# A change to a kernel

A Trainium2 kernel in Tile. Each change is traced through the code before it is run; then its result is given, and at the end why.

## The inputs

The reference program's inputs, by name, type and shape:

~~~text
L0_attn_inputs: float32 [8, 1024, 128]
L0_attn_ln_gamma: float32 [128]
L0_attn_ln_beta: float32 [128]
L0_attn_Wq: float32 [16, 16]
L0_attn_bq: float32 [16]
L0_attn_Wk: float32 [16, 16]
L0_attn_bk: float32 [16]
L0_attn_Wv: float32 [16, 16]
L0_attn_bv: float32 [16]
L0_attn_Wp: float32 [16, 16]
L0_attn_u_bias: float32 [8, 16]
L0_attn_v_bias: float32 [8, 16]
L0_attn_Wo: float32 [128, 128]
L0_attn_bo: float32 [128]
L0_ffn_Wr1: float32 [128, 64]
L0_ffn_br1: float32 [64]
L0_ffn_ln_scale: float32 [64]
L0_ffn_ln_bias: float32 [64]
L0_ffn_Wr2: float32 [64, 8]
L0_ffn_br2: float32 [8]
L0_ffn_W1: float32 [8, 128, 1024]
L0_ffn_b1: float32 [8, 1024]
L0_ffn_W2: float32 [8, 512, 128]
L0_ffn_b2: float32 [8, 128]
~~~

## The kernel

This version passes the check below. Parts that the changes do not touch are left out, as marked.

~~~python
import math
from contextlib import ExitStack
import numpy as np
import concourse.bass as bass
import concourse.bass_types as bass_types
import concourse.tile as tile
from concourse import mybir
from concourse.masks import make_identity
from concourse._compat import with_exitstack
F32 = mybir.dt.float32
BF16 = mybir.dt.bfloat16
I32 = mybir.dt.int32
AF = mybir.ActivationFunctionType
ALU = mybir.AluOpType
AX = mybir.AxisListType
PSUM = bass.MemoryType.PSUM
P = 128
NB, S, D = 8, 1024, 128
H, DH = 8, 16
HG = 4
NG = H // HG
NT = S // P
NTT = NB * NT
QB = 512
NQ = S // QB
TQ = QB // P
NE, FF = 8, 512
NFC = FF // P
DR = 64
BT = 256
HB = BT // P
# ... lines 32 to 43 stand in the diff
def _constants():
    div = np.exp(np.arange(0, D, 2, dtype=np.float32) * np.float32(-math.log(10000.0) / D))
    w = div.astype(np.float64)
    cst = np.zeros((P, C_END))
    tab = np.zeros((NG, P, 3, S))
    tab_u = np.zeros((NG, P, S))
    tab[:, :, 0] = 1.0
    pos = np.arange(S, dtype=np.float64)
    for j in range(HG):
        r = 32 * j
        cst[r + DH:r + 32, C_ONE] = 1.0
        cst[r:r + DH, C_BLK + r:C_BLK + r + 32] = 1.0
    for h in range(H):
# ... lines 57 to 60 left out
        for f in range(DH // 2):
            wf = w[DH // 2 * h + f]
            a, b = DH * h + 2 * f, DH * h + 2 * f + 1
            ra, rb = 32 * j + DH + 2 * f, 32 * j + DH + 2 * f + 1
            base = C_RPAD + 256 * g
            cst[a, base + ra] = cst[b, base + rb] = 1.0
            cst[a, base + P + rb] = cst[b, base + P + ra] = 1.0
            tab[g, [ra, rb], 0] = np.cos(pos * wf)
            tab[g, ra, 1] = np.sin(pos * wf)
            tab[g, rb, 1] = -np.sin(pos * wf)
            tab[g, ra, 2] = np.sin((pos + S - 1) * wf)
            tab[g, rb, 2] = np.cos((pos + S - 1) * wf)
            tab_u[g, ra] = np.sin((pos - 1) * wf)
            tab_u[g, rb] = np.cos((pos - 1) * wf)
# ... lines 75 to 78 left out
    rev = np.tile(NE - np.arange(NE), (P, 1))
    out = {"cst": cst, "tab": tab, "tab_u": tab_u, "lt": np.triu(np.ones((P, P)), 1), "rep": rep, "rev": rev}
    return {k: np.ascontiguousarray(v, dtype=np.float32) for k, v in out.items()}
def _units(qc):
    d0 = qc * TQ
    out = []
    for kt in range(NT):
        if kt >= d0 + TQ:
            out.append(([(1, kt, 0, QB)], [(2, 0, QB - 1, QB)] if kt == d0 + TQ else []))
        elif kt < d0:
            out.append(([(0, kt, 0, QB)], []))
    for i in range(TQ + 1):
        c = i * P
        pieces, cuts = [], []
        if i > 0:
            pieces.append((1, d0 + i - 1, 0, c))
            cuts.append((1, c, max(c - P - 1, 0), c))
        if i < TQ:
            pieces.append((0, d0 + i, c, QB))
            cuts.append((0, c, c, c + P))
        out.append((pieces, cuts))
    return out
@with_exitstack
def kernel_body(ctx: ExitStack, tc: tile.TileContext, a: dict, out: bass.AP):
    nc = tc.nc
    x_v = a["inputs"].rearrange("b (n p) e -> p (b n) e", p=P)
    out_v = out.rearrange("b (n p) e -> p (b n) e", p=P)
    keep = ctx.enter_context(tc.tile_pool(name="keep", bufs=1))
    dram = ctx.enter_context(tc.tile_pool(name="dram", bufs=1, space=bass.MemoryType.DRAM))
# ... lines 108 to 115 stand in the diff
    nc.gpsimd.memset(ones, 1.0)
    wr1_sb = keep.tile([P, DR], F32, name="wr1_sb")
    wr2_sb = keep.tile([DR, NE], F32, name="wr2_sb")
    lns = keep.tile([DR, 2], F32, name="lns")
    lt = keep.tile([P, P], F32, name="lt")
    rev = keep.tile([P, NE], F32, name="rev")
    rows_bc = keep.tile([P, DR + NE], F32, name="rows_bc")
# ... lines 123 to 132 stand in the diff
            nc.vector.tensor_tensor(s, r, r, ALU.mult)
            nc.vector.tensor_tensor(s, s, v, ALU.mult)
            nc.vector.tensor_scalar(s, s, -0.5, 1.5, ALU.mult, ALU.add)
            nc.vector.tensor_tensor(r, r, s, ALU.mult)
    def moments(pool, mv, src, n):
        st = pool.tile([P, 6], F32, name=f"st_{n}", tag="bnst")
        nc.vector.bn_stats(st, src)
# ... lines 140 to 145 stand in the diff
        ps_ms = at.enter_context(tc.tile_pool(name="ps_ms", bufs=1, space=PSUM))
        ps_av = at.enter_context(tc.tile_pool(name="ps_av", bufs=1, space=PSUM))
        def bank(name):
            return ps_ms.tile([P, QB], F32, name=name, tag="ms")
        gb = acst.tile([P, 2], F32, name="gb")
        blk = acst.tile([P, P], F32, name="blk")
        nc.scalar.dma_start(blk, a["cst"][:, C_BLK:C_BLK + P])
        kus = [acst.tile([P, S], F32, name=f"ku{g}") for g in range(NG)]
        identb = acst.tile([P, P], BF16, name="identb")
        make_identity(nc, identb)
        mu = acst.tile([P, P + 1], BF16, name="mu")
        nc.gpsimd.memset(mu, 0.0)
        nc.gpsimd.affine_select(out=mu, in_=mu, compare_op=ALU.is_ge, fill=BIG, base=-2,
                                pattern=[[1, P + 1]], channel_multiplier=-1)
        wide = acst.tile([P, (2 * TQ - 1) * P], F32, name="wide")
        nc.gpsimd.memset(wide, 0.0)
        dg = wide[:, (TQ - 1) * P:TQ * P]
        nc.gpsimd.affine_select(out=dg, in_=dg, compare_op=ALU.is_ge, fill=BIG, base=0,
                                pattern=[[-1, P]], channel_multiplier=1)
# ... lines 165 to 170 stand in the diff
            nc.vector.memset(blkb[32 * j:32 * j + 3, 32 * j:32 * j + 32], 1.0)
        spl = [acst.tile([P, TQ, P], BF16, name=f"spl{k}") for k in range(2)]
        for t in spl:
            nc.vector.memset(t, 0.0)
        wk_p = [acst.tile([P, HG, 32], F32, name=f"wk_p{g}") for g in range(NG)]
        wv_p = [acst.tile([P, HG, 32], F32, name=f"wv_p{g}") for g in range(NG)]
        wo_p = [acst.tile([P, D], F32, name=f"wo_p{g}") for g in range(NG)]
        wc = [acst.tile([P, 2, P], F32, name=f"wc{g}") for g in range(NG)]
        bias = [acst.tile([P, 4], F32, name=f"bias{g}") for g in range(NG)]
        with tc.tile_pool(name="setup", bufs=1) as sp:
            cst = sp.tile([P, C_BLK], F32, name="cst")
            nc.scalar.dma_start(cst, a["cst"][:, 0:C_BLK])
            small = sp.tile([DH, 4, DH], F32, name="small")
            for i, n in enumerate(("Wq", "Wk", "Wv", "Wp")):
                nc.scalar.dma_start(small[:, i, :], a[n])
            sb = sp.tile([DH, 3], F32, name="sb")
            for i, n in enumerate(("bq", "bk", "bv")):
                nc.scalar.dma_start(sb[:, i:i + 1], a[n].rearrange("(p o) -> p o", o=1))
            rep = sp.tile([DH, P], F32, name="rep")
            nc.scalar.dma_start(rep, a["rep"])
            uv = sp.tile([P, 2], F32, name="uv")
# ... lines 192 to 195 left out
            row = sp.tile([1, DR + NE], F32, name="row")
            nc.scalar.dma_start(row[:, 0:DR], a["br1"].rearrange("(o p) -> o p", o=1))
            nc.scalar.dma_start(row[:, DR:], a["br2"].rearrange("(o p) -> o p", o=1))
            for g in range(NG):
                nc.vector.memset(wo_p[g], 0.0)
                for j in range(HG):
                    h = HG * g + j
                    nc.scalar.dma_start(wo_p[g][32 * j:32 * j + DH, :], a["Wo"][DH * h:DH * h + DH, :])
                nc.scalar.dma_start(kus[g], a["tab_u"][g])
            nc.scalar.dma_start(wo_p[0][DH:DH + 1, :], a["bo"].rearrange("(o p) -> o p", o=1))
            nc.gpsimd.dma_start(wr1_sb, a["Wr1"])
            nc.gpsimd.dma_start(wr2_sb, a["Wr2"])
            for i, n in enumerate(("ln_scale", "ln_bias")):
# ... lines 209 to 214 stand in the diff
            rp = sp.tile([P, 67], F32, name="rp")
            nc.vector.tensor_copy(rp, pr[:, 0:67])
            pb = bank("pb")
            nc.tensor.matmul(pb[:, 0:DR + NE], lhsT=ones[0:1, :], rhs=row, start=True, stop=True)
            nc.vector.tensor_copy(rows_bc, pb[:, 0:DR + NE])
            def blocks(dst, i, h0, n):
                nc.vector.tensor_tensor(
                    dst,
                    rp[:, DH * i:DH * i + DH].unsqueeze(1).to_broadcast([P, n, DH]),
                    cst[:, C_BM + h0:C_BM + h0 + n].unsqueeze(2).to_broadcast([P, n, DH]),
                    ALU.mult,
                )
            wq_p = [sp.tile([P, HG, 32], F32, name=f"wq_p{g}") for g in range(NG)]
# ... lines 228 to 231 left out
            wq_b = sp.tile([P, H, DH], F32, name="wq_b")
            blocks(wq_b, 0, 0, H)
            wp_b = sp.tile([P, H, DH], F32, name="wp_b")
            blocks(wp_b, 3, 0, H)
            pt = bank("pt")
            nc.tensor.transpose(pt[:, 0:P], wq_b.rearrange("p h d -> p (h d)"), ident)
            wqT = sp.tile([P, P], F32, name="wqT")
            nc.vector.tensor_copy(wqT, pt[:, 0:P])
            bcol = sp.tile([P, 2], F32, name="bcol")
            nc.vector.tensor_tensor(bcol, uv, rp[:, 64:65].to_broadcast([P, 2]), ALU.add)
            for g in range(NG):
                ppad = cst[:, C_PPAD + P * g:C_PPAD + P * g + P]
                pg = bank(f"pg{g}")
                nc.tensor.matmul(pg[:, 0:2 * P], lhsT=wp_b.rearrange("p h d -> p (h d)"),
                                 rhs=cst[:, C_RPAD + 256 * g:C_RPAD + 256 * g + 256], start=True, stop=True)
                gm = sp.tile([P, 2, P], F32, name=f"gm{g}")
                nc.vector.tensor_copy(gm.rearrange("p k c -> p (k c)"), pg[:, 0:2 * P])
                pm = bank(f"pm{g}")
                nc.tensor.matmul(pm[:, 0:2 * P], lhsT=wqT, rhs=gm.rearrange("p k c -> p (k c)"), start=True, stop=True)
                nc.vector.tensor_copy(wc[g].rearrange("p k c -> p (k c)"), pm[:, 0:2 * P])
                nc.vector.tensor_tensor(wc[g][:, 0, :], wc[g][:, 0, :], wq_p[g].rearrange("p j c -> p (j c)"), ALU.add)
                pc = bank(f"pc{g}")
                for k in range(2):
                    nc.tensor.matmul(pc[:, k:k + 1], lhsT=gm[:, k, :], rhs=bcol[:, 1:2], start=True, stop=(k == 1))
                    if k == 0:
                        nc.tensor.matmul(pc[:, k:k + 1], lhsT=ppad, rhs=bcol[:, 0:1], start=False, stop=True)
# ... lines 258 to 278 stand in the diff
        blocks_ = [(b, g, qc) for b in range(NB) for g in range(NG) for qc in range(NQ)]
        units = [_units(qc) for qc in range(NQ)]
        NU = len(units[0])
        a_units = [("own", TQ - 1)] + [("oth", t) for t in range(TQ)] + [("dia", 0)] + [("own", t) for t in range(TQ - 1)]
        def flat(t):
# ... lines 284 to 289 stand in the diff
            yield "free"
            xts[b] = xt = ap1.tile([P, S], F32, name=f"xT{b}", tag="xT")
            for hf in range(NQ):
                pt = bank(f"xt{b}_{hf}")
                for n in range(TQ):
                    nc.tensor.transpose(pt[:, n * P:(n + 1) * P], xn[:, hf * TQ + n, :], ident)
                nc.scalar.activation(xt[:, hf * QB:(hf + 1) * QB], pt, AF.Identity, bias=gb[:, 1:2], scale=gb[:, 0:1])
                yield
        def keys(b, g, s):
            u, xt, ku, bs = f"{b}_{g}", xts[b], kus[g], bias[g]
            tbs = []
            for hf in range(NQ):
                tb = ap2.tile([P, 3, QB], F32, name=f"tb{u}_{hf}", tag="tb")
                nc.sync.dma_start(tb, a["tab"][g][:, :, hf * QB:hf * QB + QB])
                tbs.append(tb)
            z = ap2.tile([P, S + 1], F32, name=f"z{u}", tag="z")
            zu = ap2.tile([P, S], F32, name=f"zu{u}", tag="zu")
            kl = ap2.tile([P, S + 1], F32, name=f"kl{u}", tag="kl")
            s.update(zs=(z, zu), ks=(kl, ku))
            for t in (z, kl):
                nc.vector.memset(t[:, S:S + 1], 0.0)
            yield "free"
            for hf in range(NQ):
                c, tb = slice(hf * QB, hf * QB + QB), tbs[hf]
                ts = []
                for k in range(2):
                    pq = bank(f"pq{u}_{hf}_{k}")
                    nc.tensor.matmul(pq, lhsT=wc[g][:, k, :], rhs=xt[:, c], start=True, stop=True)
                    t = ap1.tile([P, QB], F32, name=f"t{k}{u}_{hf}", tag=f"t{k}")
                    nc.vector.scalar_tensor_tensor(t, pq, bs[:, k:k + 1], tb[:, k, :], ALU.add, ALU.mult)
                    ts.append(t)
                    if k == 0:
                        yield
                nc.gpsimd.tensor_tensor(z[:, c], ts[0], ts[1], ALU.add)
                yield
                pk = bank(f"pk{u}_{hf}")
                nc.tensor.matmul(pk, lhsT=flat(wk_p[g]), rhs=xt[:, c], start=True, stop=True)
                nc.scalar.activation(kl[:, c], pk, AF.Identity, bias=bs[:, 2:3])
                nc.gpsimd.tensor_tensor(kl[:, c], kl[:, c], tb[:, 2, :], ALU.add)
                if hf == 0:
                    yield
            for j in range(HG):
                r, e = 32 * j, 32 * j + DH
                nc.sync.dma_start(ku[r:e, :], kl[r:e, 0:S])
                nc.sync.dma_start(zu[r:e, :], z[r:e, 0:S])
                nc.sync.dma_start(zu[e:r + 32, :], z[e:r + 32, 1:S + 1])
            yield
        def values(b, g, s):
# ... lines 338 to 347 left out
            for hf in range(NQ):
                pt = bank(f"vt{u}_{hf}")
# ... lines 350 to 354 left out
        def band(n):
            b, g, qc = blocks_[n]
# ... lines 357 to 367 left out
            pt = bank(f"pbt{n}").rearrange("p (t c) -> p t c", c=P)
# ... lines 369 to 376 left out
        def pieces_a(n, k):
            qc = blocks_[n][2]
# ... lines 379 to 386 left out
        def pieces_b(n, k):
            qc = blocks_[n][2]
            return [(up, kt * P, qc * QB + c0, c1 - c0, c0) for up, kt, c0, c1 in units[qc][k][0]]
        def products(work):
            lists = []
            for j, ps, (n, k), byq, begun, more in work:
                b, g, qc = blocks_[n]
# ... lines 394 to 399 left out
            for i in range(max(len(l) for l in lists)):
                for l in lists:
                    if i < len(l):
                        j, ps, lhs, rhs, l0, r0, w, c0, first, final = l[i]
# ... lines 404 to 435 left out
        def cut(n, k):
            px = pxs[n, k]
            for up, c, lo, hi in units[blocks_[n][2]][k][1]:
# ... lines 439 to 441 left out
                elif up:
                    nc.gpsimd.affine_select(out=w, in_=w, compare_op=ALU.is_ge, fill=0.0, base=c - P - 2 - lo,
                                            pattern=[[0, HG], [-1, hi - lo]], channel_multiplier=1)
                else:
                    nc.gpsimd.affine_select(out=w, in_=w, compare_op=ALU.is_ge, fill=0.0, base=0,
                                            pattern=[[0, HG], [1, hi - lo]], channel_multiplier=-1)
        def shifts(n):
# ... lines 449 to 458 left out
            pt = ps_ms.tile([P, QB], BF16, name=f"mt{n}", tag="ms")
# ... lines 460 to 463 left out
            yield
        def weigh(n, k):
            b, g, qc = blocks_[n]
            va, px = state[b, g]["va"], pxs.pop((n, k))
            if k == 0:
                avs[n] = ps_av.tile([P, QB], F32, name=f"av{n}", tag="av")
            for up, kt, c0, c1 in units[qc][k][0]:
# ... lines 471 to 473 left out
        def beside(n):
            b, g, qc = blocks_[n]
            q0 = qc * QB
            pm = bank(f"pm{n}")
            nc.tensor.matmul(pm, lhsT=blkb, rhs=mts[n], start=True, stop=True)
            eb = ap2.tile([P, QB], F32, name=f"eb{n}", tag="eb")
            nc.vector.tensor_tensor(eb, pm, bands.pop(n)[0], ALU.add)
            nc.scalar.activation(eb, eb, AF.Exp)
            nc.gpsimd.tensor_tensor(eb, eb, state[b, g]["vt"][:, q0 + 1:q0 + 1 + QB], ALU.mult)
            ebs[n] = eb
            yield
        def close(n):
            b, g, qc = blocks_[n]
            cx = ap1.tile([P, QB], F32, name=f"cx{n}", tag="cx")
            nc.vector.tensor_tensor(cx, avs.pop(n), ebs.pop(n), ALU.add)
            yield
            pn = bank(f"pn{n}").rearrange("p (t c) -> p t c", c=P)
            for t in range(TQ):
                nc.tensor.transpose(pn[:, t, :], cx[:, t * P:(t + 1) * P], ident)
            rd = ap1.tile([P, TQ, HG], F32, name=f"rd{n}", tag="rd")
            nc.vector.reciprocal(rd, pn.rearrange("p t (j x) -> p t j x", x=32)[:, :, :, DH])
            rx = ap1.tile([P, TQ * HG, 32], F32, name=f"rx{n}", tag="rx")
            nc.gpsimd.tensor_copy(rx, flat(rd).unsqueeze(2).to_broadcast([P, TQ * HG, 32]))
            yield
            pr_ = bank(f"pr{n}")
            for t in range(TQ):
                nc.tensor.transpose(pr_[:, t * P:(t + 1) * P], flat(rx[:, t * HG:(t + 1) * HG, :]), ident)
            nc.vector.tensor_tensor(cx, cx, pr_, ALU.mult)
            yield
            po = bank(f"po{n}").rearrange("p (n e) -> p n e", e=D)
            for t in range(TQ):
                nc.tensor.matmul(po[:, t, :], lhsT=cx[:, t * P:(t + 1) * P], rhs=wo_p[g], start=True, stop=True)
            t0 = b * NT + qc * TQ
            nc.vector.tensor_tensor(xall[:, t0:t0 + TQ, :], po, xall[:, t0:t0 + TQ, :], ALU.add)
            yield
# ... lines 509 to 521 stand in the diff
        for m, (b, g) in enumerate(groups):
            state[b, g] = {}
            t0 = 2 * NU * m
            if m > 0:
                if g == 0:
                    add(t0 - 2 * NU + 3, t0 - 9, 2, prepare, b)
                add(t0 - NU + 2, t0 - 2, 1, keys, b, g, state[b, g])
                add(t0 - NU + 7, t0 + 6, 1, values, b, g, state[b, g])
        for n in range(len(blocks_)):
            t0 = NU * n
            add(t0 + 2, t0 + 6, 3, band, n)
            add(t0 + LAG_B + 2, t0 + LAG_B + 8, 1, beside, n)
        def run(gen):
            for _ in gen:
                pass
        with tc.manual_schedule():
            run(prepare(0))
# ... lines 539 to 546 stand in the diff
                ready = [e for e in live if e[1] <= h]
                if full and len(ready) < 2 and not any(e[0] <= h // 2 for e in ready):
                    return
                ready.sort(key=lambda e: e[0])
                for e in ready:
                    e[1] = h + e[2]
                    did = next(e[3], "end")
                    if did == "end":
                        live.remove(e)
                    if did is None:
                        break
            def now(t, lag):
                return divmod(t - lag, NU) if lag <= t < total + lag else None
            free, soon = [0, 1], [2, 3, 4, 5]
            begun = {}
            for t in range(last):
                ua, ub = now(t, 0), now(t, LAG_B)
                if ua and ua[1] == 0:
                    mx[ua[0]] = [ap2.tile([P, TQ, HG], F32, name=f"{m}{ua[0]}", tag=m) for m in ("own", "oth")]
                    mx[ua[0]].append(ap2.tile([P, HG, TQ], F32, name=f"dia{ua[0]}", tag="dia"))
                for half in range(2):
                    ja, jb = ((0, 1), (2, 3)) if half == 0 else ((2, 3), (0, 1))
                    kb = free
# ... lines 570 to 572 left out
                    if ub:
                        pb_ = [begun.pop(k) if k in begun else scores(k) for k in kb]
# ... lines 575 to 594 left out
                    free, soon = rest, kb + ka
                    if half == 0:
                        w = now(t, LAG_W)
                        if w:
                            weigh(*w)
                            if w[1] == NU - 1:
                                cl = close(w[0])
                                next(cl)
                                live.append([t + 8, 2 * t + 2, 2, cl])
                    elif ua and ua[1] == NU - 1:
                        sh = shifts(ua[0])
                        next(sh)
# ... lines 607 to 721 stand in the diff
            return t
        KB = REG // BT
        steps = tab([[0, NE], [BT, KB]], "steps")
        eid = tab([[REG, NE]], "eid")
# ... lines 726 to 731 stand in the diff
        nc.vector.tensor_tensor(tk, cnt.unsqueeze(2).to_broadcast([P, NE, KB]), steps, ALU.is_gt)
        nblk = rk.tile([P, NE], F32, name="nblk")
        nc.vector.tensor_reduce(nblk, tk, AX.X, ALU.add)
        ends = rk.tile([P, NE], F32, name="ends")
        nc.vector.tensor_copy(ends[:, 0:1], nblk[:, 0:1])
        for e in range(1, NE):
            nc.vector.tensor_tensor(ends[:, e:e + 1], ends[:, e - 1:e], nblk[:, e:e + 1], ALU.add)
        done = rk.tile([P, NBLK, NE], F32, name="done")
        tmp = rk.tile([P, NBLK, NE], F32, name="tmp")
        eb_ = rk.tile([P, NBLK], F32, name="eb_")
        kb = rk.tile([P, NBLK], F32, name="kb")
        cb = rk.tile([P, NBLK], F32, name="cb")
        def wide_(t):
            return t.unsqueeze(1).to_broadcast([P, NBLK, NE])
        nc.vector.tensor_tensor(done, wide_(ends), bi, ALU.is_le)
        nc.vector.tensor_reduce(eb_, done, AX.X, ALU.add)
        nc.vector.tensor_tensor(done, done, wide_(nblk), ALU.mult)
        nc.vector.tensor_reduce(kb, done, AX.X, ALU.add)
        nc.vector.tensor_tensor(kb, bi[:, :, 0], kb, ALU.subtract)
        nc.vector.tensor_tensor(tmp, eb_.unsqueeze(2).to_broadcast([P, NBLK, NE]), ee, ALU.is_equal)
        nc.vector.tensor_tensor(tmp, tmp, wide_(cnt), ALU.mult)
        nc.vector.tensor_reduce(cb, tmp, AX.X, ALU.add)
        nc.vector.tensor_scalar(kb, kb, float(BT), None, ALU.mult)
        rel = rk.tile([P, NBLK, HB], F32, name="rel")
        ok = rk.tile([P, NBLK, HB], F32, name="ok")
        def halves(t):
            return t.unsqueeze(2).to_broadcast([P, NBLK, HB])
        nc.vector.tensor_tensor(rel, inrow, halves(kb), ALU.add)
        nc.vector.tensor_tensor(ok, rel, halves(cb), ALU.is_lt)
        unused = tab([[BT, NBLK], [1, HB]], "unused", NPAIR, HB)
        nc.vector.scalar_tensor_tensor(unused, ok, 0.0, unused, ALU.is_equal, ALU.mult)
        nc.vector.tensor_copy(yoff, unused)
        nc.vector.scalar_tensor_tensor(kb, eb_, float(REG), kb, ALU.mult, ALU.add)
        nc.vector.tensor_scalar(brow[:, 1, :], kb, float(NE * REG), None, ALU.min)
        nc.vector.tensor_scalar(brow[:, 0, :], eb_, float(NE - 1), float(P), ALU.min, ALU.mult)
    wp = ctx.enter_context(tc.tile_pool(name="wp", bufs=WBUFS))
    xp = ctx.enter_context(tc.tile_pool(name="xp", bufs=XBUFS))
    f2 = ctx.enter_context(tc.tile_pool(name="f2", bufs=2))
    f3 = ctx.enter_context(tc.tile_pool(name="f3", bufs=3))
    ps_h = ctx.enter_context(tc.tile_pool(name="ps_h", bufs=4, space=PSUM))
# ... lines 772 to 778 stand in the diff
                order.enter_context(tc.issue_after(issued[-2].ins))
            row = nc.sync.value_load(brow[0:1, k, i:i + 1], min_val=0, max_val=most)
        rows = src[bass.ds(row, n), :]
        if n > P:
            rows = rows.rearrange("(p r) x -> p (r x)", p=P)
        issued.append(nc.sync.dma_start(to, rows))
    def fetch_rows(i):
        xb = xp.tile([P, HB, XW], F32, name=f"xb{i}", tag="xb")
        fetch(xb.rearrange("p r x -> p (r x)"), xs, 1, i, NE * REG, BT)
        return xb
    def fetch_weights(i):
# ... lines 790 to 792 left out
    def turn_in(i, xb):
        pt = ps_x.tile([P, BT], F32, name=f"xp{i}", tag="x")
        for k in range(HB):
            nc.tensor.transpose(pt[:, k * P:(k + 1) * P], xb[:, k, 0:D], ident)
        xt = f2.tile([P, BT], F32, name=f"xt{i}", tag="xt")
        nc.vector.tensor_copy(xt, pt)
        return xt
    W2_0, B1_0 = 2 * FF, 2 * FF + NFC * D
    B2_0 = B1_0 + 2 * NFC
    def hidden(i, wb, xt):
        gt = f2.tile([P, NFC, BT], F32, name=f"gt{i}", tag="gt")
        for c in range(NFC):
            ph = ps_h.tile([P, 2, BT], F32, name=f"h{i}_{c}", tag="h")
            nc.tensor.matmul(ph[:, 1, :], lhsT=wb[:, FF + c * P:FF + (c + 1) * P], rhs=xt, start=True, stop=True)
            nc.tensor.matmul(ph[:, 0, :], lhsT=wb[:, c * P:(c + 1) * P], rhs=xt, start=True, stop=True)
            gl = f3.tile([P, BT], F32, name=f"gl{i}_{c}", tag="gl")
            nc.scalar.activation(gl, ph[:, 1, :], AF.Gelu_apprx_tanh, bias=wb[:, B1_0 + NFC + c:B1_0 + NFC + c + 1])
            nc.vector.scalar_tensor_tensor(gt[:, c, :], ph[:, 0, :], wb[:, B1_0 + c:B1_0 + c + 1], gl, ALU.add, ALU.mult)
        return gt
    def result(i, wb, xb, gt):
        y = ps_y.tile([P, BT], F32, name=f"y{i}", tag="y")
        for c in range(NFC):
            nc.tensor.matmul(y, lhsT=wb[:, W2_0 + c * D:W2_0 + (c + 1) * D], rhs=gt[:, c, :], start=(c == 0), stop=(c == NFC - 1))
        yb = f2.tile([P, BT], F32, name=f"yb{i}", tag="yb")
        nc.scalar.activation(yb, y, AF.Identity, bias=wb[:, B2_0:B2_0 + 1])
        return i, xb, yb
    def send(i, xb, yb):
        pt = ps_t.tile([P, HB, D], F32, name=f"yp{i}", tag="t")
        for k in range(HB):
            nc.tensor.transpose(pt[:, k, :], yb[:, k * P:(k + 1) * P], ident)
        yo = f3.tile([P, HB, D], F32, name=f"yo{i}", tag="yo")
# ... lines 824 to 848 left out
    for b in range(NB):
        sl = slice(b * NT, (b + 1) * NT)
        yk = []
        for k in range(2):
            t = fin.tile([P, NT, D], F32, name=f"yk{b}_{k}", tag=f"yk{k}")
            r0 = k * NB * S + b * S
# ... lines 855 to 867 left out
    return np.concatenate(parts, axis=2).reshape(NE * P, WW)
# ... lines 869 to 886 left out
~~~

## The check

Each version is built for the chip and then run in the instruction-level simulator with its race detector on. The run must end, and the outputs must be finite and agree with the reference within bounds. A version can fail by a data race, a semaphore race, a deadlock, NaN or inf, wrong values, a read of memory that it has not written, or a refusal by the build. The simulator fills memory that was never written with NaN and refuses most reads of bytes that still belong to an earlier tile. Tile gives a tile its slot at its first write; tiles of one tag take their slots in the order in which the code first writes them, while other ready work may be reordered; a deadlock over slots is found when the kernel is built.

## Change 1, to the kernel above

~~~diff
--- before.py
+++ after.py
@@ -32,12 +32,12 @@
 WBUFS, XBUFS = 4, 7
 NPAIR = 2 * NB * S
 NBLK = NPAIR // BT + NE - 1
-REG = NB * S
+REG = NB * S + BT
 XW = D + 2
 WW = 2 * FF + NFC * D + 2 * NFC + 1
 SCALE = 1.0 / math.sqrt(D)
 BIG = -1.0e30
-PBUFS = 4
+PBUFS = 3
 C_PPAD, C_RPAD = 0, 256
 C_BM, C_ONE, C_BLK = 768, 776, 777
 C_END = 905
@@ -108,8 +108,7 @@
     xs = dram.tile([NE * REG + BT, XW], F32, name="xs")
     ys = dram.tile([NPAIR + NBLK * BT, D], F32, name="ys")
     xall = keep.tile([P, NTT, D], F32, name="xall")
-    for b in range(NB):
-        nc.sync.dma_start(xall[:, b * NT:(b + 1) * NT, :], x_v[:, b * NT:(b + 1) * NT, :])
+    nc.sync.dma_start(xall[:, 0:NT, :], x_v[:, 0:NT, :])
     ident = keep.tile([P, P], F32, name="ident")
     make_identity(nc, ident)
     ones = keep.tile([P, P], F32, name="ones")
@@ -123,10 +122,14 @@
     mv1 = keep.tile([P, NTT, 2], F32, name="mv1")
     mv2 = keep.tile([P, NTT, 2], F32, name="mv2")
     r1 = keep.tile([P, NTT], F32, name="r1")
-    def rsqrt(pool, r, var, eps, tag):
-        v = pool.tile([P, NTT], F32, name=f"rv_{tag}", tag="rs_v")
+    offs = keep.tile([P, NE], F32, name="offs")
+    dsts = keep.tile([P, NTT, 2], I32, name="dsts")
+    zero = keep.tile([P, HB * XW], F32, name="zero")
+    def rsqrt(pool, r, var, eps):
+        n = var.shape[1]
+        v = pool.tile([P, n], F32, name="rs_v", tag=f"rs_v{n}")
+        s = pool.tile([P, n], F32, name="rs_s", tag=f"rs_s{n}")
         nc.vector.tensor_scalar(v, var, float(eps), None, ALU.add)
-        s = pool.tile([P, NTT], F32, name=f"rs_{tag}", tag="rs_s")
         nc.vector.tensor_scalar(s.bitcast(I32), v.bitcast(I32), 1, None, ALU.logical_shift_right)
         nc.vector.tensor_scalar(r.bitcast(I32), s.bitcast(I32), -1.0, 1597463007.0, ALU.mult, ALU.add)
         for _ in range(4):
@@ -140,6 +143,10 @@
         nc.vector.bn_aggr(mv[:, n, :], st)
     def col(mv, k):
         return mv[:, :, k:k + 1].rearrange("p n o -> p (n o)")
+    xs_v = bass_types.dram_disjoint_views(xs, 2 * NTT)
+    nc.vector.memset(zero, 0.0)
+    nc.gpsimd.iota(dsts, pattern=[[P, NTT], [NB * S, 2]], base=0, channel_multiplier=1)
+    nc.gpsimd.iota(offs, pattern=[[REG, NE]], base=0, channel_multiplier=0, allow_small_or_imprecise_dtypes=True)
     with ExitStack() as at:
         acst = at.enter_context(tc.tile_pool(name="acst", bufs=1))
         sct = [at.enter_context(tc.tile_pool(name=f"ps_s{k}", bufs=1, space=PSUM)) for k in range(6)]
@@ -165,6 +172,7 @@
         nc.vector.tensor_copy(wide[:, TQ * P:TQ * P + 1], mu[:, P:P + 1])
         onesb = acst.tile([P, P], BF16, name="onesb")
         nc.vector.memset(onesb, 1.0)
+        ltb = acst.tile([P, P], BF16, name="ltb")
         blkb = acst.tile([P, P], BF16, name="blkb")
         nc.vector.memset(blkb, 0.0)
         for j in range(HG):
@@ -209,6 +217,12 @@
                 nc.gpsimd.dma_start(lns[:, i:i + 1], a[n].rearrange("(p o) -> p o", o=1))
             nc.gpsimd.dma_start(lt, a["lt"])
             nc.gpsimd.dma_start(rev, a["rev"])
+            nc.gpsimd.dma_start(xs[NE * REG:NE * REG + BT, :].rearrange("(p r) x -> p (r x)", p=P), zero)
+            nc.gpsimd.dma_start(ys[NPAIR:NPAIR + P, :], zero[:, 0:D])
+            nc.vector.tensor_scalar(wr2_sb, wr2_sb, 0.5, None, ALU.mult)
+            nc.vector.tensor_copy(ltb, lt)
+            for b in range(1, NB):
+                nc.scalar.dma_start(xall[:, b * NT:(b + 1) * NT, :], x_v[:, b * NT:(b + 1) * NT, :])
             pr = bank("pr")
             nc.tensor.matmul(pr[:, 0:64], lhsT=rep, rhs=small.rearrange("p w d -> p (w d)"), start=True, stop=True)
             nc.tensor.matmul(pr[:, 64:67], lhsT=rep, rhs=sb, start=True, stop=True)
@@ -258,21 +272,6 @@
                 nc.tensor.matmul(pc[:, 2:4], lhsT=ppad, rhs=rp[:, 65:67], start=True, stop=True)
                 nc.vector.tensor_copy(bias[g], pc[:, 0:4])
                 nc.vector.tensor_tensor(bias[g][:, 3:4], bias[g][:, 3:4], cst[:, C_ONE:C_ONE + 1], ALU.add)
-            for n in range(NTT):
-                moments(sp, mv1, xall[:, n, :], n)
-            var2 = sp.tile([P, NTT], F32, name="var2")
-            r1b = sp.tile([P, NTT], F32, name="r1b")
-            rsqrt(sp, r1, col(mv1, 1), 1e-5, "a")
-            nc.vector.tensor_tensor(var2, r1, r1, ALU.mult)
-            nc.vector.tensor_tensor(var2, var2, col(mv1, 1), ALU.mult)
-            rsqrt(sp, r1b, var2, 1e-5, "b")
-            nc.vector.tensor_tensor(r1, r1, r1b, ALU.mult)
-        zero = acst.tile([P, 4 * XW], F32, name="zero")
-        nc.vector.memset(zero, 0.0)
-        nc.gpsimd.dma_start(ys[NPAIR:NPAIR + P, :], zero[:, 0:D])
-        nc.gpsimd.dma_start(xs[NE * REG:, :].rearrange("(p r) x -> p (r x)", p=P), zero[:, 0:HB * XW])
-        for r0 in range(0, NE * REG, 4 * P):
-            nc.gpsimd.dma_start(xs[r0:r0 + 4 * P, :].rearrange("(p r) x -> p (r x)", p=P), zero)
         ap1 = at.enter_context(tc.tile_pool(name="ap1", bufs=1))
         ap2 = at.enter_context(tc.tile_pool(name="ap2", bufs=2))
         app = at.enter_context(tc.tile_pool(name="app", bufs=PBUFS))
@@ -284,6 +283,18 @@
             return t.rearrange("p j c -> p (j c)")
         def prepare(b):
             sl = slice(b * NT, (b + 1) * NT)
+            for n in range(b * NT, (b + 1) * NT):
+                moments(rk, mv1, xall[:, n, :], n)
+                if n % 2:
+                    yield "free"
+            var, var2 = col(mv1, 1)[:, sl], rk.tile([P, NT], F32, name=f"var2{b}", tag="var2")
+            rb = rk.tile([P, NT], F32, name=f"rb{b}", tag="rb")
+            rsqrt(rk, r1[:, sl], var, 1e-5)
+            nc.vector.tensor_tensor(var2, r1[:, sl], r1[:, sl], ALU.mult)
+            nc.vector.tensor_tensor(var2, var2, var, ALU.mult)
+            yield "free"
+            rsqrt(rk, rb, var2, 1e-5)
+            nc.vector.tensor_tensor(r1[:, sl], r1[:, sl], rb, ALU.mult)
             xn = ap1.tile([P, NT, D], F32, name=f"xn{b}", tag="xn")
             nc.gpsimd.tensor_tensor(xn, xall[:, sl, :], col(mv1, 0)[:, sl].unsqueeze(2).to_broadcast([P, NT, D]), ALU.subtract)
             nc.gpsimd.tensor_tensor(xn, xn, r1[:, sl].unsqueeze(2).to_broadcast([P, NT, D]), ALU.mult)
@@ -509,13 +520,117 @@
             if g == NG - 1:
                 for t in range(t0, t0 + TQ):
                     moments(ap2, mv2, xall[:, t, :], t)
+                now_ = now_at[0]
+                live.append([now_ // 2 + 40, now_ + 1, 2, route(b, qc)])
             yield "free"
+        def route(b, qc):
+            u, t0 = f"{b}_{qc}", b * NT + qc * TQ
+            sl = slice(t0, t0 + TQ)
+            def small(name, shape, dt=F32):
+                return rk.tile([P] + shape, dt, name=f"{name}{u}", tag=name)
+            rw = ap2.tile([P, TQ, 2, XW], F32, name=f"rw{u}", tag="rw")
+            xn = rw[:, :, 0, 0:D]
+            r2 = small("r2", [TQ])
+            rsqrt(rk, r2, col(mv2, 1)[:, sl], 1e-5)
+            nc.gpsimd.tensor_tensor(xn, xall[:, sl, :], col(mv2, 0)[:, sl].unsqueeze(2).to_broadcast([P, TQ, D]), ALU.subtract)
+            nc.gpsimd.tensor_tensor(xn, xn, r2.unsqueeze(2).to_broadcast([P, TQ, D]), ALU.mult)
+            nc.vector.tensor_copy(rw[:, :, :, D + 1:XW].bitcast(I32), dsts[:, sl, :].unsqueeze(3))
+            yield "free"
+            nc.scalar.copy(rw[:, :, 1, 0:D], xn)
+            pt = bank(f"yt{u}")
+            for n in range(TQ):
+                nc.tensor.transpose(pt[:, n * P:(n + 1) * P], rw[:, n, 0, 0:D], ident)
+            xlT = ap1.tile([P, QB], F32, name=f"xlT{u}", tag="xlT")
+            nc.scalar.copy(xlT, pt)
+            yield
+            ph = bank(f"ph{u}")[:, 0:TQ * DR].rearrange("p (n k) -> p n k", k=DR)
+            for n in range(TQ):
+                nc.tensor.matmul(ph[:, n, :], lhsT=xlT[:, n * P:(n + 1) * P], rhs=wr1_sb, start=True, stop=True)
+            hs = small("hs", [TQ, DR])
+            mvh = small("mvh", [TQ, 2])
+            nc.vector.tensor_tensor(hs, ph, rows_bc[:, 0:DR].unsqueeze(1).to_broadcast([P, TQ, DR]), ALU.add)
+            yield
+            for n in range(TQ):
+                moments(rk, mvh, hs[:, n, :], n)
+            rh = small("rh", [TQ])
+            rsqrt(rk, rh, col(mvh, 1), 1e-6)
+            nc.gpsimd.tensor_tensor(hs, hs, col(mvh, 0).unsqueeze(2).to_broadcast([P, TQ, DR]), ALU.subtract)
+            nc.gpsimd.tensor_tensor(hs, hs, rh.unsqueeze(2).to_broadcast([P, TQ, DR]), ALU.mult)
+            yield "free"
+            pt = bank(f"ht{u}")
+            for n in range(TQ):
+                nc.tensor.transpose(pt[0:DR, n * P:(n + 1) * P], hs[:, n, :], ident)
+            hT = ap1.tile([DR, QB], F32, name=f"hT{u}", tag="hT")
+            nc.scalar.activation(hT, pt[0:DR, :], AF.Identity, bias=lns[:, 1:2], scale=lns[:, 0:1])
+            th = ap1.tile([DR, QB], F32, name=f"th{u}", tag="th")
+            nc.gpsimd.tensor_tensor(th, hT, hT, ALU.mult)
+            nc.gpsimd.tensor_scalar(th, th, 0.044715, 1.0, ALU.mult, ALU.add)
+            nc.gpsimd.tensor_tensor(th, th, hT, ALU.mult)
+            nc.scalar.activation(th, th, AF.Tanh, scale=0.7978845608028654)
+            yield
+            nc.vector.scalar_tensor_tensor(hT, th, 1.0, hT, ALU.add, ALU.mult)
+            yield "free"
+            pl = bank(f"pl{u}")[:, 0:TQ * NE].rearrange("p (n k) -> p n k", k=NE)
+            for n in range(TQ):
+                nc.tensor.matmul(pl[:, n, :], lhsT=hT[:, n * P:(n + 1) * P], rhs=wr2_sb, start=True, stop=True)
+            lg = small("lg", [TQ, NE])
+            nc.vector.tensor_tensor(lg, pl, rows_bc[:, DR:].unsqueeze(1).to_broadcast([P, TQ, NE]), ALU.add)
+            yield
+            def over(t):
+                return t.unsqueeze(2).to_broadcast([P, TQ, NE])
+            ex, tt = small("ex", [TQ, NE]), small("tt", [TQ, NE])
+            ss = [small(f"s{k}", [TQ, NE]) for k in range(2)]
+            top = small("top", [TQ])
+            ms = [small(f"m{k}", [TQ]) for k in range(2)]
+            nc.vector.tensor_reduce(top, lg, AX.X, ALU.max)
+            nc.vector.tensor_tensor(lg, lg, over(top), ALU.subtract)
+            nc.scalar.activation(ex, lg, AF.Exp)
+            yield "free"
+            def first(sel, src, m):
+                nc.vector.tensor_reduce(m, src, AX.X, ALU.max)
+                nc.vector.tensor_tensor(tt, src, over(m), ALU.is_equal)
+                nc.vector.tensor_tensor(tt, tt, rev.unsqueeze(1).to_broadcast([P, TQ, NE]), ALU.mult)
+                nc.vector.tensor_reduce(top, tt, AX.X, ALU.max)
+                nc.vector.tensor_tensor(sel, tt, over(top), ALU.is_equal)
+            first(ss[0], ex, ms[0])
+            nc.vector.scalar_tensor_tensor(lg, ss[0], -4.0, ex, ALU.mult, ALU.add)
+            first(ss[1], lg, ms[1])
+            sel = small("sel", [TQ + 1, NE], BF16)
+            nc.vector.tensor_tensor(sel[:, 0:TQ, :], ss[0], ss[1], ALU.add)
+            nc.vector.memset(sel[:, TQ:TQ + 1, :], 0.0)
+            nc.vector.tensor_tensor(top, ms[0], ms[1], ALU.add)
+            nc.vector.reciprocal(top, top)
+            for k in range(2):
+                nc.vector.tensor_tensor(rw[:, :, k, D:D + 1], ms[k].unsqueeze(2), top.unsqueeze(2), ALU.mult)
+            yield "free"
+            pr = bank(f"rank{u}")[:, 0:(TQ + 1) * NE].rearrange("p (n k) -> p n k", k=NE)
+            nc.tensor.matmul(pr[:, 0:TQ, :], lhsT=ltb, rhs=sel[:, 0:TQ, :], start=True, stop=False)
+            nc.tensor.matmul(pr[:, TQ, :], lhsT=ltb, rhs=sel[:, TQ, :], start=False, stop=False)
+            for n in range(TQ):
+                nc.tensor.matmul(pr[:, n + 1:TQ + 1, :], lhsT=onesb,
+                                 rhs=sel[:, n:n + 1, :].to_broadcast([P, TQ - n, NE]), start=False, stop=(n == TQ - 1))
+            pos, at_ = small("pos", [TQ + 1, NE]), small("at", [TQ, NE])
+            nc.vector.tensor_tensor(pos, pr, offs.unsqueeze(1).to_broadcast([P, TQ + 1, NE]), ALU.add)
+            nc.vector.tensor_copy(offs, pos[:, TQ, :])
+            slot = ap2.tile([P, TQ, 2], I32, name=f"slot{u}", tag="slot")
+            for k in range(2):
+                nc.vector.tensor_tensor(at_, pos[:, 0:TQ, :], ss[k], ALU.mult)
+                nc.vector.tensor_reduce(top, at_, AX.X, ALU.add)
+                nc.vector.tensor_copy(slot[:, :, k], top)
+            yield
+            for n in range(TQ):
+                for k in range(2):
+                    nc.gpsimd.indirect_dma_start(
+                        xs_v[2 * (t0 + n) + k], bass.IndirectOffsetOnAxis(ap=slot[:, n, k:k + 1], axis=0),
+                        rw[:, n, k, :], None)
+                    yield "free"
         xts, state, bands, mx, mts, pxs, avs, ebs = {}, {}, {}, {}, {}, {}, {}, {}
         groups = [(b, g) for b in range(NB) for g in range(NG)]
         ap3 = at.enter_context(tc.tile_pool(name="ap3", bufs=3))
+        rk = at.enter_context(tc.tile_pool(name="rk", bufs=1))
         LAG_B, LAG_W = NU + 1, NU + 3
         total = len(blocks_) * NU
-        last = total + LAG_W + 12
+        last = total + LAG_W + 30
         side = []
         def add(slot, due, gap, make, *args):
             side.append((2 * slot, due, gap, make, args))
@@ -539,8 +654,9 @@
             run(keys(0, 0, state[0, 0]))
             run(values(0, 0, state[0, 0]))
             side.sort(key=lambda e: e[0])
-            live = []
+            live, now_at = [], [0]
             def aside(h, full):
+                now_at[0] = h
                 while side and side[0][0] <= h:
                     _, due, gap, make, args = side.pop(0)
                     live.append([due, h, gap, make(*args)])
@@ -607,115 +723,13 @@
                         live.append([0, 2 * t + 2, 1, sh])
                     aside(2 * t + half, half == 0)
             assert not live and not side
+    issued = []
     fp = ctx.enter_context(tc.tile_pool(name="fp", bufs=1))
-    xs_v = bass_types.dram_disjoint_views(xs, 2 * NTT)
     ys_v = bass_types.dram_disjoint_views(ys, NBLK * HB)
     brow = fp.tile([P, 2, NBLK], I32, name="brow")
     yoff = fp.tile([P, NBLK, HB], I32, name="yoff")
     with ExitStack() as ro:
-        rk = ro.enter_context(tc.tile_pool(name="rk", bufs=1))
-        r2p = ro.enter_context(tc.tile_pool(name="r2p", bufs=2))
-        ps_w = ro.enter_context(tc.tile_pool(name="ps_w", bufs=2, space=PSUM))
-        ps_n = ro.enter_context(tc.tile_pool(name="ps_n", bufs=2, space=PSUM))
-        rows = rk.tile([P, NTT, 2, XW], F32, name="rows")
-        dsts = rk.tile([P, NTT, 2], I32, name="dsts")
-        nc.gpsimd.iota(dsts, pattern=[[P, NTT], [NB * S, 2]], base=0, channel_multiplier=1)
-        nc.vector.tensor_copy(rows[:, :, :, D + 1:XW].bitcast(I32), dsts.unsqueeze(3))
-        ltb = rk.tile([P, P], BF16, name="ltb")
-        nc.vector.tensor_copy(ltb, lt)
-        onesb = rk.tile([P, P], BF16, name="onesb")
-        nc.gpsimd.memset(onesb, 1.0)
-        offs = rk.tile([P, NE], F32, name="offs")
-        nc.gpsimd.iota(offs, pattern=[[REG, NE]], base=0, channel_multiplier=0, allow_small_or_imprecise_dtypes=True)
-        r2 = rk.tile([P, NTT], F32, name="r2")
-        rsqrt(rk, r2, col(mv2, 1), 1e-5, "c")
-        hs = rk.tile([P, NTT, DR], F32, name="hs")
-        mvh = rk.tile([P, NTT, 2], F32, name="mvh")
-        for b in range(NB):
-            sl = slice(b * NT, (b + 1) * NT)
-            xn = rows[:, sl, 0, 0:D]
-            nc.gpsimd.tensor_tensor(xn, xall[:, sl, :], col(mv2, 0)[:, sl].unsqueeze(2).to_broadcast([P, NT, D]), ALU.subtract)
-            nc.gpsimd.tensor_tensor(xn, xn, r2[:, sl].unsqueeze(2).to_broadcast([P, NT, D]), ALU.mult)
-            nc.vector.tensor_copy(rows[:, sl, 1, 0:D], xn)
-            pt = ps_w.tile([P, S], F32, name=f"yt{b}", tag="w")
-            for n in range(NT):
-                nc.tensor.transpose(pt[:, n * P:(n + 1) * P], rows[:, b * NT + n, 0, 0:D], ident)
-            xlT = r2p.tile([P, S], F32, name=f"xlT{b}", tag="xlT")
-            nc.scalar.copy(xlT, pt)
-            ph = ps_n.tile([P, NT, DR], F32, name=f"ph{b}", tag="n")
-            for n in range(NT):
-                nc.tensor.matmul(ph[:, n, :], lhsT=xlT[:, n * P:(n + 1) * P], rhs=wr1_sb, start=True, stop=True)
-            nc.vector.tensor_tensor(hs[:, sl, :], ph, rows_bc[:, 0:DR].unsqueeze(1).to_broadcast([P, NT, DR]), ALU.add)
-            for n in range(b * NT, (b + 1) * NT):
-                moments(r2p, mvh, hs[:, n, :], n)
-        rh = rk.tile([P, NTT], F32, name="rh")
-        rsqrt(rk, rh, col(mvh, 1), 1e-6, "d")
-        lg = rk.tile([P, NTT, NE], F32, name="lg")
-        for b in range(NB):
-            sl = slice(b * NT, (b + 1) * NT)
-            hb = hs[:, sl, :]
-            nc.gpsimd.tensor_tensor(hb, hb, col(mvh, 0)[:, sl].unsqueeze(2).to_broadcast([P, NT, DR]), ALU.subtract)
-            nc.gpsimd.tensor_tensor(hb, hb, rh[:, sl].unsqueeze(2).to_broadcast([P, NT, DR]), ALU.mult)
-            pt = ps_w.tile([P, S], F32, name=f"ht{b}", tag="w")
-            for n in range(NT):
-                nc.tensor.transpose(pt[0:DR, n * P:(n + 1) * P], hs[:, b * NT + n, :], ident)
-            hT = r2p.tile([DR, S], F32, name=f"hT{b}", tag="hT")
-            nc.scalar.activation(hT, pt[0:DR, :], AF.Gelu_apprx_tanh, bias=lns[:, 1:2], scale=lns[:, 0:1])
-            pl = ps_n.tile([P, NT, NE], F32, name=f"pl{b}", tag="n")
-            for n in range(NT):
-                nc.tensor.matmul(pl[:, n, :], lhsT=hT[:, n * P:(n + 1) * P], rhs=wr2_sb, start=True, stop=True)
-            nc.vector.tensor_tensor(lg[:, sl, :], pl, rows_bc[:, DR:].unsqueeze(1).to_broadcast([P, NT, NE]), ALU.add)
-        def over(t):
-            return t.unsqueeze(2).to_broadcast([P, NTT, NE])
-        revb = rev.unsqueeze(1).to_broadcast([P, NTT, NE])
-        ex = rk.tile([P, NTT, NE], F32, name="ex")
-        tt = rk.tile([P, NTT, NE], F32, name="tt")
-        ss = [rk.tile([P, NTT, NE], F32, name=f"s{k}") for k in range(2)]
-        top = rk.tile([P, NTT], F32, name="top")
-        ms = [rk.tile([P, NTT], F32, name=f"m{k}") for k in range(2)]
-        nc.vector.tensor_reduce(top, lg, AX.X, ALU.max)
-        nc.vector.tensor_tensor(lg, lg, over(top), ALU.subtract)
-        nc.scalar.activation(ex, lg, AF.Exp)
-        def first(sel, src, m):
-            nc.vector.tensor_reduce(m, src, AX.X, ALU.max)
-            nc.vector.tensor_tensor(tt, src, over(m), ALU.is_equal)
-            nc.vector.tensor_tensor(tt, tt, revb, ALU.mult)
-            nc.vector.tensor_reduce(top, tt, AX.X, ALU.max)
-            nc.vector.tensor_tensor(sel, tt, over(top), ALU.is_equal)
-        first(ss[0], ex, ms[0])
-        nc.vector.scalar_tensor_tensor(lg, ss[0], -4.0, ex, ALU.mult, ALU.add)
-        first(ss[1], lg, ms[1])
-        sel = rk.tile([P, NTT + 1, NE], BF16, name="sel")
-        nc.vector.tensor_tensor(sel[:, 0:NTT, :], ss[0], ss[1], ALU.add)
-        nc.vector.memset(sel[:, NTT:NTT + 1, :], 0.0)
-        nc.vector.tensor_tensor(top, ms[0], ms[1], ALU.add)
-        nc.vector.reciprocal(top, top)
-        for k in range(2):
-            nc.vector.tensor_tensor(rows[:, :, k, D:D + 1], ms[k].unsqueeze(2), top.unsqueeze(2), ALU.mult)
-        slot = rk.tile([P, NTT, 2], I32, name="slot")
-        for b in range(NB):
-            b0 = b * NT
-            pr = ps_n.tile([P, NT + 1, NE], F32, name=f"rank{b}", tag="n")
-            nc.tensor.matmul(pr[:, 0:NT, :], lhsT=ltb, rhs=sel[:, b0:b0 + NT, :], start=True, stop=False)
-            nc.tensor.matmul(pr[:, NT, :], lhsT=ltb, rhs=sel[:, NTT, :], start=False, stop=False)
-            for n in range(NT):
-                nc.tensor.matmul(pr[:, n + 1:NT + 1, :], lhsT=onesb,
-                                 rhs=sel[:, b0 + n:b0 + n + 1, :].to_broadcast([P, NT - n, NE]),
-                                 start=False, stop=(n == NT - 1))
-            pos = r2p.tile([P, NT + 1, NE], F32, name=f"pos{b}", tag="pos")
-            nc.vector.tensor_tensor(pos, pr, offs.unsqueeze(1).to_broadcast([P, NT + 1, NE]), ALU.add)
-            nc.vector.tensor_copy(offs, pos[:, NT, :])
-            for k in range(2):
-                at_ = r2p.tile([P, NT, NE], F32, name=f"at{b}_{k}", tag="at")
-                nc.vector.tensor_tensor(at_, pos[:, 0:NT, :], ss[k][:, b0:b0 + NT, :], ALU.mult)
-                af = r2p.tile([P, NT], F32, name=f"af{b}_{k}", tag="af")
-                nc.vector.tensor_reduce(af, at_, AX.X, ALU.add)
-                nc.vector.tensor_copy(slot[:, b0:b0 + NT, k], af)
-            for n in range(b0, b0 + NT):
-                for k in range(2):
-                    nc.gpsimd.indirect_dma_start(
-                        xs_v[2 * n + k], bass.IndirectOffsetOnAxis(ap=slot[:, n, k:k + 1], axis=0),
-                        rows[:, n, k, :], None)
+        rk = ro.enter_context(tc.tile_pool(name="rk2", bufs=1))
         def tab(pattern, name, base=0, chan=0):
             t = rk.tile([P] + [c for _, c in pattern], F32, name=name)
             nc.gpsimd.iota(t, pattern=pattern, base=base, channel_multiplier=chan, allow_small_or_imprecise_dtypes=True)
@@ -726,6 +740,14 @@
         inrow = tab([[0, NBLK], [1, HB]], "inrow", 0, HB)
         bi = tab([[1, NBLK], [0, NE]], "bi")
         ee = tab([[0, NBLK], [1, NE]], "ee")
+        tail = rk.tile([P, NE], I32, name="tail")
+        nc.vector.tensor_copy(tail, offs)
+        for e in range(NE):
+            with ExitStack() as order:
+                if len(issued) > 1:
+                    order.enter_context(tc.issue_after(issued[-2].ins))
+                row = nc.sync.value_load(tail[0:1, e:e + 1], min_val=0, max_val=NE * REG - BT)
+            issued.append(nc.sync.dma_start(xs[bass.ds(row, BT), :].rearrange("(p r) x -> p (r x)", p=P), zero))
         cnt = rk.tile([P, NE], F32, name="cnt")
         nc.vector.tensor_tensor(cnt, offs, eid, ALU.subtract)
         tk = rk.tile([P, NE, KB], F32, name="tk")
@@ -772,7 +794,6 @@
     ps_x = ctx.enter_context(tc.tile_pool(name="ps_x", bufs=1, space=PSUM))
     ps_y = ctx.enter_context(tc.tile_pool(name="ps_y", bufs=2, space=PSUM))
     ps_t = ctx.enter_context(tc.tile_pool(name="ps_t", bufs=1, space=PSUM))
-    issued = []
     def fetch(to, src, k, i, most, n):
         with ExitStack() as order:
             if len(issued) > 1:
~~~

### Trace

**1. The hunks in order.**
- `REG` 8192 → 8448, `PBUFS` 4 → 3.
- `xall` batch 0 stays on sync; batches 1–7 move to scalar inside setup.
- `offs`, `dsts`, `zero` become `keep` tiles; `rsqrt` sizes its temporaries by `n`, with tags `rs_v{n}`, `rs_s{n}`.
- `xs_v`, memset of `zero`, two iotas move to the front.
- `ltb` in `acst`. `wr2_sb` is halved. Only `xs[NE*REG:]` and a piece of `ys` are zeroed.
- LN1 statistics move into `prepare`. `close` appends `route`, which carries the routing per 512 tokens, on bank tag `ms` and pools `rk`, `ap1`, `ap2`.
- `last` tail 12 → 30, `now_at` added, `issued` moved up.
- The old routing is removed; a `tail` loop zeroes 256 rows per expert.

**2. Does every row of `xs` that is fetched have a writer?** The bulk clearing is gone. Expert e starts at e·8448, and `offs` ends at e·8448 + cnt. Rows below it come from the scatters. The tail DMA writes 256 rows from there, `xs[bass.ds(row, BT), :]`. Blocks per expert are the number of steps 0, 256, …, 32·256 below cnt, which is ceil(cnt/256), so the last row read is at most cnt + 254. For cnt = 0 no block is made. For cnt = 8192 there are 32 blocks and no tail row is read. Idle blocks have `kb` clamped to `NE*REG`, and those 256 rows are written from `zero` in setup. Every fetched row is covered.

**3. Does a tail overwrite real rows or leave its bounds?** With cnt = 8192 for e = 7, row = 7·8448 + 8192 = 67328, which equals `max_val=NE*REG - BT`. The end is the region's own end, so the next expert is untouched. `zero` is 2·130 = 260 columns, and 256 rows as `(p r) x` with r = 2 give 260. Shapes agree.

**4. Are scatter, tail and fetch ordered?** Different queues do not order DMAs; the Trainium skill's DMA page asks for a completion semaphore. Tile tracks accesses to `xs`, and the fetch reads `xs` itself just as the tail writes it. The body of `dram_disjoint_views` is not printed; scatter and tail bytes are disjoint in any case, and the tail's address depends on `offs` after the last route. Creating the views before the setup write concerns rows at `NE*REG` and above, where no scatter lands. The value load follows the form that `fetch` uses, with `issued` now defined before both.

**5. Is the gelu still the same?** `th` = hT², then ·0.044715 + 1, then ·hT, then tanh(0.79788·), then (th + 1)·hT; the missing 0.5 is in `wr2_sb`, scaled once after its load. The bias `br2` sits in `rows_bc` and is added unscaled. GpSimd touches `th`, `hT`, `hs` and `rw`, all in SBUF, and no PSUM tile, so the PSUM ban is kept.

**6. Does the rank accumulation survive the smaller shape?** The first matmul writes columns 0–31 with start and clears the bank's bits. The next writes 32–39 without start onto cleared bits, so it overwrites with zero. The `onesb` matmuls then add, n = 0 onto groups 1–4 and n = 3 onto group 4 only. All sit in one step of the `ms` tile, and TensorE completes matmuls in program order. Group 4 becomes the total on all partitions, so `offs` and `tail[0:1]` are right.

**7. Can interleaved routes deadlock on one-slot tags?** Routes of the two `qc` of a batch start about 18 half-steps apart, and the earlier has the lower due, so it steps first whenever both are ready. Lives in steps are short: `hs` 3–5, `hT` 5–7, `lg` 7–9, `top` 8–10, `ss` and `sel` 9–10. A lag of two or three steps suffices; undelayed, the second starts when the first is near step 10. `rw` and `slot` live to step 18 but have two slots, and a third route comes 54 half-steps after the second. `rs_v4` and `bnst` are used up within a step. No cycle appears.

**8. Does the lower `PBUFS` hold?** A px for unit t is produced at `LAG_B` = 10 and popped by `weigh` at `LAG_W` = 12. While t is written, t−1 and t−2 are alive and t−3 was weighed one unit earlier. That is three. The lines that first write px are left out, so this rests on the two lags.

**9. Does `prepare` still finish before `keys` reads `xts[b]`?** It now has eight steps before its end instead of three. For b = 1, t0 = 36: it starts at half-step 42 with due 27, and `keys` starts at 58 with due 34. Step 7 sets `xts[b]`. Undelayed, steps fall at 42, 44, …, so step 7 is at 54. With `band` blocking at 44 and 47 and `shifts` at 54, the steps fall at 42, 45, 48, 50, 52, 55, 57. Step 7 is still before 58, and step 8 at 59 sorts ahead of `keys`, whose first step only loads tables. `band`'s yields are left out, so the margin is thin but positive on this count. Routes have dues about 40 units ahead of their start and do not precede `prepare`.

**10. Does `assert not live and not side` hold?** NU = 9, total 288, last 330, so the last half-step is 659. The final `weigh` is at t = 299. `close` steps only on odd half-steps once little is ready: 601, 603, 605, then 607 appends the route. Its 19 calls at two half-steps each begin at 609. The earlier route, held back three times by `close`, blocks it at 609 and 615, so it begins at 611 and ends near 649. That leaves about ten half-steps.

**11. Operands, names and space.** `rk` is bound before `run(prepare(0))`. A repeated tile name in one pool already occurs (`pm0` in setup and in `beside`). `rs_v` therefore closes too. `var.shape[1]` is 8 or 4, matching `r1[:, sl]` and `r2`. All 130 columns of `rw` are written: the normalised data, the gate in step 9, the id in step 1. SBUF grows by roughly 18 KiB, against about 10 KiB for the freed px slot and old `zero`; the total cannot be formed from the printed lines.

**12. Weighing.** No certain fault was found. The open points are the SBUF total, the yields inside `band`, and the px lifetime. The riskiest new access is the fetch of rows past an expert's count, no longer pre-zeroed; `issued.append(nc.sync.dma_start(xs[bass.ds(row, BT), :]...` closes it. The forecast is a pass, with a slot deadlock or lack of space as the likeliest failures.

Verdict before the run: it passes the check (chance of passing: 75 in 100).

### Result

The version deadlocked.

~~~text
DeadlockException: Deadlock detected!
Tile rw1_0_4808 (needed by I-4831, InstTensorTensor from kernel.py::535) is waiting for a slot of tag 'rw' of pool 'ap2' (bufs=2); all of that tag's slots are held by rw0_0_2599, rw0_1_3230.
Tile sc4_4871 (needed by I-4873, InstMatmult from kernel.py::416) is waiting for a slot of tag 'sc4' (without tag= or offset=, a tile's tag is its name) of pool 'ps_s4' (bufs=1); all of that tag's slots are held by sc4_4836.
If the tiles on a line above must be live at the same time, raise bufs= for their tag or give some of them another tag.
  line 904, in kernel: with tile.TileContext(nc) as tc:
~~~

## Trying a fix

`rw1_0`, first written by I-4831, wants a slot of `rw`; `rw0_0` and `rw0_1` hold both. Each is read until its route's eight scatters. Within `manual_schedule` the third route's first call was likely written before the first route's last scatter. `close` appends a route with due `now_ // 2 + 40`, behind nearly all work for about 80 half-steps, and `aside` breaks at every bare `yield`; the third comes about 72 half-steps after the first. Nineteen calls can therefore remain unfinished, against step 7. The `sc4` line likely follows. The set-off is `live.append` of `route` with no bound. The single-slot `rk` tags need a lag as well. A repair must bound the routes where they start: the predecessor ranked, the one before it sent. More `rw` slots would not protect `rk`.

~~~diff
--- before.py
+++ after.py
@@ -526,4 +526,7 @@
         def route(b, qc):
             u, t0 = f"{b}_{qc}", b * NT + qc * TQ
+            turn = b * NQ + qc
+            while n_ranked[0] < turn or n_sent[0] < turn - 1:
+                yield "free"
             sl = slice(t0, t0 + TQ)
             def small(name, shape, dt=F32):
@@ -618,4 +621,5 @@
                 nc.vector.tensor_reduce(top, at_, AX.X, ALU.add)
                 nc.vector.tensor_copy(slot[:, :, k], top)
+            n_ranked[0] += 1
             yield
             for n in range(TQ):
@@ -625,4 +629,5 @@
                         rw[:, n, k, :], None)
                     yield "free"
+            n_sent[0] += 1
         xts, state, bands, mx, mts, pxs, avs, ebs = {}, {}, {}, {}, {}, {}, {}, {}
         groups = [(b, g) for b in range(NB) for g in range(NG)]
@@ -631,5 +636,5 @@
         LAG_B, LAG_W = NU + 1, NU + 3
         total = len(blocks_) * NU
-        last = total + LAG_W + 30
+        last = total + LAG_W + 60
         side = []
         def add(slot, due, gap, make, *args):
@@ -640,5 +645,5 @@
             if m > 0:
                 if g == 0:
-                    add(t0 - 2 * NU + 3, t0 - 9, 2, prepare, b)
+                    add(t0 - 2 * NU + 1, t0 - 9, 2, prepare, b)
                 add(t0 - NU + 2, t0 - 2, 1, keys, b, g, state[b, g])
                 add(t0 - NU + 7, t0 + 6, 1, values, b, g, state[b, g])
@@ -655,5 +660,5 @@
             run(values(0, 0, state[0, 0]))
             side.sort(key=lambda e: e[0])
-            live, now_at = [], [0]
+            live, now_at, n_ranked, n_sent = [], [0], [0], [0]
             def aside(h, full):
                 now_at[0] = h
~~~

A third `rw` or `slot` is now written only after an earlier route's last scatter, and the `rk` tags are reused only after ranking. Waiting routes end later, so `last` gets 30 more units, and an overdue route may hold back `prepare`, which therefore starts four half-steps earlier. The new risks are the final assert, a missing `xts[b]` and changed order among left-out steps; a fault hidden behind the deadlock may also appear. Chance of passing: 62 in 100.

The patched version passed the check.

The pass confirms that bounding the open routes removes the deadlock; nothing ran on a chip. It does not prove the `last` and `prepare` hunks, which no run tested alone. The gate cures the fault for the check and gives up the overlap of two routes before ranking, keeping scatters beside the next route. `close` has the same unbounded shape: `next(cl)` writes the single-slot `cx` without asking whether the previous `close` ended.

## Why change 1 failed

A tile is released only after all its accessors, so under `manual_schedule` a tag can need as many slots as generators can be open between its first write and last use. That follows from Tile's release rule and the order in which `aside` steps the generators, which `manual_schedule` keeps on each engine. Before the change, routing ran after the attention stack in straight line, with one `rows` and one `slot` for all tokens, so neither slot was ever reused.

On a chip. The build stops while the instructions are being ordered, so no program exists and nothing reaches a chip.

The trace in hindsight. Step 7 went wrong. It looked at the right tag and closed it with "`rw` and `slot` live to step 18 but have two slots, and a third route comes 54 half-steps after the second". The spacing is right: 27 units lie between blocks 3 and 6. The pace was assumed: "undelayed", a call every two half-steps.

In the 72 half-steps between the starts of routes (0,0) and (1,0), printed generators alone claim about 34 `None` yields: two `keys` with six each, four `close` with three each, four `beside` with one each, four `shifts` with one each, two in `prepare`. `band` and `values` come on top, and each route adds five of its own. Most lines of `band` and `values` are left out, so the exact delay of the first route cannot be counted from the printed code. Step 9 counted exactly such blocking for `prepare`. Its sentence that routes "do not precede `prepare`" has the same gap as step 7: `prepare` is due 6 units after its slot and a route 40 units after its start, so a route still open more than 34 units after it began sorts ahead of a `prepare` that starts then.

Lower due, on which step 7 relied, gives precedence but not exclusion. Step 10's finish near 649 leaves out any backlog of older routes. Its conclusion likely held all the same, since the error came on leaving `TileContext`, after the assert. The patched version waits on `n_ranked` and `n_sent` instead of relying on spacing. Step 12 did rank a slot deadlock among the likeliest failures.

To carry over. When a generator that holds a tile across yields is handed to a low-priority scheduler, count the slots of its tag against how many such generators can be open under the worst delay the scheduler allows, not at its nominal gap.
